# A change to a kernel

A Trainium2 kernel in raw Bass. Each change is traced through the code before it is run; then its result is given, and at the end why.

## The inputs

From the reference program:

~~~python
kernel_name = 'mk_gnn_ffn_d2_gnn_r8_45d8c4'
~~~

The reference program's inputs, by name, type and shape:

~~~text
x: float32 [6250, 256]
src: int32 [100000]
dst: int32 [100000]
edge_type_8: int32 [100000]
L0_gnn_W: float32 [8, 256, 256]
L0_gnn_attn_src: float32 [8, 32]
L0_gnn_attn_dst: float32 [8, 32]
L0_ffn_router_w: float32 [32, 256]
L0_ffn_router_b: float32 [32]
L0_ffn_W1: float32 [32, 256, 64]
L0_ffn_b1: float32 [32, 64]
L0_ffn_W2: float32 [32, 64, 256]
L0_ffn_b2: float32 [32, 256]
L1_gnn_weight: float32 [256, 256]
L1_gnn_attn_l: float32 [4, 64]
L1_gnn_attn_r: float32 [4, 64]
L1_ffn_Wr: float32 [256, 8]
L1_ffn_br: float32 [8]
L1_ffn_ln_g: float32 [8, 256]
L1_ffn_ln_b: float32 [8, 256]
L1_ffn_W1: float32 [8, 256, 1024]
L1_ffn_b1: float32 [8, 1024]
L1_ffn_W2: float32 [8, 1024, 256]
L1_ffn_b2: float32 [8, 256]
~~~

## The kernel

This version passes the check below. Parts that the changes do not touch are left out, as marked.

~~~python
import concourse.bass as bass
from concourse import mybir
from contextlib import ExitStack
F32 = mybir.dt.float32
I32 = mybir.dt.int32
F16 = mybir.dt.float16
BF16 = mybir.dt.bfloat16
ALU = mybir.AluOpType
ACT = mybir.ActivationFunctionType
AX = mybir.AxisListType
P = 128
N = 6250
D = 256
DC = D // P
NT = -(-N // P)
TAIL = N - (NT - 1) * P
NPAD = NT * P
E = 100000
R, H0, HD0 = 8, 8, 32
H1, HD1 = 4, 64
E0, F0 = 32, 64
E1, F1 = 8, 1024
EPS = 1e-5
W0 = D + H0
G = 2
GE = G * P
GROUPS0 = (E + NT * (GE - 1)) // GE + 1
SG = 4
STEPS0 = -(-GROUPS0 // SG)
ST = SG * G
WK = P // H0
WS0 = WK // SG
WIN0 = -(-STEPS0 // WS0)
STEPS = WIN0 * WS0
GT = WIN0 * WK
GC = -(-(GT + 1) // P)
RING = 10
LAG = 2 * WS0
K18 = WK + 2
MW = GE + 4
XW = D + 2
NOWHERE = float(1 << 20)
BITS = 64
assert BITS ** SG <= 1 << 24 and NT <= BITS
assert WS0 == 4 and GROUPS0 <= STEPS0 * SG <= GT and GC * P >= GT
class Chain:
    def __init__(self, eng, sem):
        self.eng, self.sem, self.n = eng, sem, 0
    def link(self, ins):
        ins.then_inc(self.sem, 1)
        self.n = self.n + 1
        self.eng.wait_ge(self.sem, self.n)
class Count:
    def __init__(self, stage, name, ahead):
        self.sem, self.ahead = stage.sem(name), ahead
    def start(self, eng):
        eng.sem_inc(self.sem, self.ahead)
    def done(self, eng, t):
        eng.wait_ge(self.sem, t + 1 + self.ahead)
    def slot(self, eng, t):
        eng.wait_ge(self.sem, t + 1)
class Landed:
    def __init__(self, stage, name, slots, dmas=1):
        self.sems, self.step = [stage.sem(f"{name}{u}") for u in range(slots)], 16 * dmas
    def start(self, eng):
        for sem in self.sems:
            eng.sem_inc(sem, self.step)
    def slot(self, eng, i, u):
        eng.wait_ge(self.sems[u], (i + 1) * self.step)
    def all(self, eng, n):
        for u, sem in enumerate(self.sems):
            eng.wait_ge(sem, ((n - u + len(self.sems) - 1) // len(self.sems) + 1) * self.step)
class Stage:
    def __init__(self, nc, name):
        self.nc, self.name, self.ctx, self.sems = nc, name, ExitStack(), []
    def __enter__(self):
        return self
    def __exit__(self, *a):
        self.ctx.close()
        if self.sems:
            self.nc.clear_and_free_semaphores(self.sems)
            self.nc.all_engine_barrier()
    def sb(self, name, shape, dt=F32, side="left"):
        return self.ctx.enter_context(self.nc.sbuf_tensor(f"{self.name}_{name}", shape, dt, side=side))
    def banks(self, n=8):
        return [self.ctx.enter_context(self.nc.psum_tensor(f"{self.name}_bank{i}", [P, 512], F32)) for i in range(n)]
    def sem(self, name):
        self.sems.append(self.nc.alloc_semaphore(f"{self.name}_{name}"))
        return self.sems[-1]
    def block(self):
        return self.ctx.enter_context(self.nc.Block())
def col(ap, start, size=1):
    out = ap[:, start:start + size] if isinstance(start, int) else ap[:, bass.ds(start, size)]
    if size == 1 and len(ap.shape) > 2:
        names = " ".join("abcd"[: len(ap.shape) - 2])
        out = out.rearrange(f"p o {names} -> p (o {names})")
    return out
def flat(ap):
    names = " ".join("abcd"[: len(ap.shape) - 1])
    return ap.rearrange(f"p {names} -> p ({names})")
def rows(ap, start, size):
    return ap[start:start + size, :] if isinstance(start, int) else ap[bass.ds(start, size), :]
def tiles(eng, n, unroll, body, base=0):
    with eng.Fori(0, n // unroll) as i:
        for u in range(unroll):
            body(i * unroll + u, u)
    for t in range(n - n % unroll, n):
        body(t, t % unroll)
def turns(eng, n, unroll, body):
    with eng.Fori(0, n // unroll) as i:
        for u in range(unroll):
            body(i, u)
    for u in range(n % unroll):
        body(n // unroll, u)
def rounds(eng, n, unroll, body):
    for u in range(unroll):
        body(0, u)
    with eng.Fori(1, n // unroll) as i:
        for u in range(unroll):
            body(i, u)
    for u in range(n % unroll):
        body(n // unroll, u)
class Norm:
# ... lines 124 to 199 left out
def relation_rows(nc, a, k):
    with Stage(nc, "rows") as s:
        bank = s.banks()
# ... lines 203 to 205 left out
        iota_i, col_i = s.sb("iota_i", [P, GE], I32), s.sb("col_i", [P, 1], I32)
        lane = s.sb("lane", [P, GE])
        wn = s.sb("w_natural", [P, R, DC, D])
        ablk = s.sb("attn_blocks", [P, DC, 2 * H0])
        HW, CW = R * W0, R * W0 + R * H0
# ... lines 211 to 216 left out
        hb = s.sb("h_rows", [P, 2, R, W0])
        ends_i, ends_f = s.sb("line_end_i", [1, 2, 2 * GE], I32), s.sb("row_zero", [1, GE])
# ... lines 219 to 221 left out
        win = s.sb("window", [NT, 2, GE], I32)
# ... lines 223 to 226 left out
        g_row, g_dst = s.sb("group_rows", [P, GC, GE], I32), s.sb("group_dst", [P, GC, GE], I32)
        valid = s.sb("valid", [P, GC, GE])
        node, local16 = s.sb("node", [P, GC, GE]), s.sb("local16", [P, GC, GE], BF16)
        turned = s.sb("to_turn", [P, 3, GC, GE])
        type_i = g_dst
        MC0 = 4
        seen, mask = s.sb("node_rows", [P, MC0, GE]), s.sb("masks", [P, MC0, 3, MW])
# ... lines 234 to 254 left out
        def w_turned(n, r):
            return (wcat[n][:, :, r * W0:r * W0 + D], bank[2 + r % 4][:, :].rearrange("p (c o) -> p c o", c=DC))
        def v_turned(n, i):
            c, j = divmod(i, 2)
            to = wcat[n][:, c, HW:CW].rearrange("p (r h) -> p r h", r=R) if j else wcat[n][:, c, 0:HW].rearrange("p (r w) -> p r w", r=R)[:, :, D:W0]
# ... lines 260 to 262 left out
        def vectors(eng, j, name):
            eng.wait_ge(cleared, 1)
            with nc.allow_non_contiguous_dma(reason="attention vectors, one word a lane"):
                for h in range(H0):
                    p0 = h * HD0 % P
                    eng.dma_start(ablk[p0:p0 + HD0, h * HD0 // P, j * H0 + h:j * H0 + h + 1],
                                  a[name][h:h + 1, :].rearrange("a b -> b a")).then_inc(attn_in, 16)
        @block.gpsimd
        def _(pool):
            nc.gpsimd.memset(ablk[:, :, :], 0.0).then_inc(cleared, 1)
            nc.gpsimd.memset(k.x[:, NT - 1, :], 0.0).then_inc(cleared, 1)
            nc.gpsimd.iota(ends_i[:, 0, :], [[N * R // (2 * GE), 2 * GE]], base=0, channel_multiplier=0).then_inc(cleared, 1)
            nc.gpsimd.memset(ends_i[:, 1, :], 1 << 20).then_inc(cleared, 1)
            nc.gpsimd.memset(ends_f[:, :], -2.0).then_inc(cleared, 1)
            nc.gpsimd.iota(iota_i[:, :], [[1, GE]], base=0, channel_multiplier=0).then_inc(iotas, 1)
# ... lines 278 to 292 left out
            for n in range(WIN0 // MC0):
# ... lines 294 to 297 left out
                for w in range(MC0):
                    g0 = 1 + (n * MC0 + w) * WK
                    pool.dma_start(seen[:, w, :], k.node_tab[g0:g0 + WK, :].rearrange("g (o e) -> g o e", o=1).broadcast_to([WK, H0, GE])).then_inc(seen_in, 16)
# ... lines 301 to 304 left out
                parts = [(mask[:, :, 0, 1:GE], d[:, :, 1:GE], d[:, :, 0:GE - 1])] + [
                    (mask[:, :, 1 + j, 0:GE], d, d[:, :, e:e + 1].broadcast_to([P, MC0, GE])) for j, e in enumerate((0, GE - 1))]
# ... lines 307 to 315 left out
        def _(sp):
# ... lines 317 to 323 left out
            with nc.allow_non_contiguous_dma(reason="the first edge of each run of 128, attention vectors"):
# ... lines 325 to 333 left out
                sp.dma_start(first[:, :], line(k.first_s).broadcast_to([NT, NF])).then_inc(first_in, 16)
# ... lines 335 to 340 left out
                for t in range(NT):
# ... lines 342 to 360 left out
                    if t == 23:
# ... lines 362 to 364 left out
                        sp.dma_start(lst[:, :], nt[:, :, GE - 1]).then_inc(ends_in, 16)
                        sp.dma_start(prv[:, :], k.node_tab[0:GT, :].rearrange("(w g) e -> w g e", g=WK)[:, :, GE - 1]).then_inc(ends_in, 16)
# ... lines 367 to 412 left out
        def _(v):
# ... lines 414 to 448 left out
            def cuts():
                v.wait_ge(wins, 32)
                for j in range(2):
                    ch.link(nc.vector.tensor_scalar(junk[0:NT, 0:GE], win[:, j, :], lim[:, j:j + 1], 0.0, ALU.is_lt, ALU.add, accum_out=cut[:, j:j + 1]))
                ch.link(nc.vector.tensor_tensor(cut[:, :], cut[:, :], pos[:, :], ALU.add))
                ch.link(nc.vector.tensor_tensor(need[:, :], cut[:, 1:2], cut[:, 0:1], ALU.subtract))
                ch.link(nc.vector.tensor_scalar(need[:, :], need[:, :], float(GE - 1), None, ALU.add))
                ch.link(nc.vector.tensor_copy(need_i[:, :], need[:, :]))
                ch.link(nc.vector.tensor_scalar(need_i[:, :], need_i[:, :], GE.bit_length() - 1, None, ALU.arith_shift_right))
                ch.link(nc.vector.tensor_copy(need[:, :], need_i[:, :]))
                v.sem_inc(need_ok, 1)
            def block_lines():
                v.wait_ge(start_ps, 1)
                ch.link(nc.vector.tensor_copy(bl[:, 0:1], bank[7][0:NT, 0:1]))
                ch.link(nc.vector.scalar_tensor_tensor(bl[:, 1:2], bl[:, 0:1], float(-GE), cut[:, 0:1], ALU.mult, ALU.add))
# ... lines 464 to 467 left out
            def groups():
# ... lines 469 to 477 left out
                ch.link(nc.vector.scalar_tensor_tensor(got[:, 1, :], grp[:, :], float(GE), got[:, 1, :], ALU.mult, ALU.add))
# ... lines 479 to 545 left out
            def turn5():
# ... lines 547 to 554 left out
                h3 = lambda t: t.rearrange("w (o c) -> w o c", o=1).broadcast_to([WIN0, H0, WK])
# ... lines 556 to 646 left out
def attend0(nc, a, k):
    with Stage(nc, "sum") as s:
        bank = s.banks()
        pick_b, side_b, w_b, sum_b = bank[0:2], bank[2], bank[3], bank[4:8]
        DVE, PE = mybir.EngineType.DVE, mybir.EngineType.PE
        ring = s.sb("ring", [P, RING * ST, W0])
        near, far = s.sb("local_rows", [P, 2, ST * P], BF16), s.sb("distance", [P, ST * P], BF16)
        off = s.sb("distance_by_lane", [P, ST * P], BF16)
        hotT, hot = s.sb("one_hot_T", [P, 2, ST, P], F16), s.sb("one_hot", [P, 3, ST, P])
        minus, unit = s.sb("minus_col", [P, 1]), s.sb("pick_unit", [P, 1])
        rel, kept, part = s.sb("relation", [P, 2, ST, R]), s.sb("kept_relation", [P, ST, R * H0]), s.sb("dst_part", [P, ST, H0])
        score = s.sb("score", [P, 2, G, WK, H0])
        raw, seg, diff, ex = (s.sb(n, [P, GE]) for n in ("raw", "segment_max", "under_max", "exp"))
        mask, gate = s.sb("masks", [P, 2, 3, MW]), s.sb("gates", [1, 2, 4, H0, K18])
        ends = s.sb("ends", [1, 2, H0, K18])
        S = H0 * K18 + 2
        links = s.sb("links", [1, 2 * S])
        carry, carry_c = s.sb("carry", [1, 2, WK, H0]), s.sb("carry_col", [P, 2])
        top, drop, fade = (s.sb(n, [1, H0]) for n in ("top", "drop", "fade"))
        gain = s.sb("gain", [P, H0])
# ... lines 667 to 670 left out
        turn_at = {(w + 1) * WS0: w for w in range(WIN0)}
        ends_at, carry_at, weigh_at, fade_at = ({n + later: w for n, w in turn_at.items()} for later in range(1, 5))
        assert LAG == 2 * WS0 and RING >= LAG + 2
# ... lines 674 to 678 left out
        hot_ok, msg_ok, summed, added = (s.sem(n) for n in ("one_hot_ready", "messages_ready", "summed", "added"))
        score_ps, raw_ok, seg_ok, ends_ps, ends_ok, linked, carry_ok, carry_ps, carry_c_ok, max_ok, diff_ok, exp_ok, w_ps, w_ok = (s.sem(n) for n in (
            "scores_turned", "raw_ready", "segment_max_ready", "ends_in_psum", "ends_ready", "ends_linked", "carry_ready", "carry_in_psum", "carry_columns_ready",
            "max_carried", "under_max_ready", "exp_ready", "weights_in_psum", "weights_ready"))
        low_ok, top_ok, drop_ok, fade_ok, less_ok, gain_ps, gain_ok, faded = (s.sem(n) for n in (
# ... lines 684 to 687 left out
        def _(pool):
            nc.gpsimd.memset(zero[:, :], 0.0).then_inc(zero_ok, 1)
            for n in range(STEPS0):
                if n >= RING:
                    pool.wait_ge(summed, (n - RING + 1) * SG)
                for t in range(n * ST, (n + 1) * ST):
                    nc.gpsimd.indirect_dma_start(ring[:, t % (RING * ST), :], None, k.h_tab,
                                                 bass.IndirectOffsetOnAxis(k.edge_row[:, t:t + 1], 0)).then_inc(gathered[n % RING], 16)
        @block.sync
        def _(sp):
            def near_load(n):
                sp.dma_start(near[:, n % 2, :], k.local_tab[n * SG:(n + 1) * SG, :].rearrange("(o g) e -> o (g e)", o=1).broadcast_to([P, ST * P])).then_inc(near_in[n % 2], 16)
# ... lines 700 to 708 left out
            for n in range(STEPS0 - 2):
                sp.wait_ge(far_ok, n + 1)
                near_load(n + 2)
                w = (n - 9) // WS0
                if n >= 9 and n % WS0 == 1 and w + 2 < WIN0:
                    sp.wait_ge(diff_ok, w + 1)
                    tables(w + 2)
            for w in range((STEPS0 - 3 - 9) // WS0 + 1, WIN0 - 2):
                sp.wait_ge(diff_ok, w + 1)
                tables(w + 2)
            sp.wait_ge(zeroed, 32)
        @block.scalar
        def _(act):
            act.wait_ge(minus_ok, 2)
            def turn(n):
                p = n % 2
                act.wait_ge(near_in[p], 16 * (n // 2 + 1))
                if n:
                    act.wait_ge(turned, n)
                nc.scalar.activation(far[:, :], near[:, p, :], ACT.Abs, bias=minus[:, 0:1]).then_inc(far_ok, 1)
                act.wait_ge(far_ok, n + 1)
                if n >= 2:
                    act.wait_ge(picked, n - 1)
                nc.scalar.activation(flat(hotT[:, p, :, :]), far[:, :], ACT.Relu, scale=-1.0 / DS, bias=unit[:, 0:1]).then_inc(turned, 1)
            def one_hot(m):
                if m:
                    act.wait_ge(hot_ok, m)
                for u in range(ST):
                    last = nc.scalar.activation(off[:, u * P:(u + 1) * P], k.iota[:, :], ACT.Abs, bias=k.minus_local[:, m * ST + u:m * ST + u + 1])
                last.then_inc(off_ok, 1)
                act.wait_ge(off_ok, m + 1)
                if m >= 3:
                    act.wait_ge(summed, (m - 2) * SG)
                nc.scalar.activation(flat(hot[:, m % 3, :, :]), off[:, :], ACT.Relu, scale=-1.0, bias=k.ones[:, 0:1]).then_inc(hot_ok, 1)
            def exps(w):
                act.wait_ge(drop_ok, w + 1)
                nc.scalar.activation(fade[:, :], drop[:, :], ACT.Exp).then_inc(fade_ok, 1)
                act.wait_ge(diff_ok, w + 1)
                nc.scalar.activation(ex[:, :], diff[:, :], ACT.Exp).then_inc(exp_ok, 1)
            def weights(w):
                act.wait_ge(w_ps, w + 1)
                at = w * WS0 % RING
                whole = min(WS0, RING - at)
                for at, first, steps in ((at, 0, whole), (0, whole, WS0 - whole)):
                    if steps:
                        last = nc.scalar.activation(ring[:, at * ST:(at + steps) * ST, D:W0], w_b[:, first * ST * H0:(first + steps) * ST * H0].rearrange("p (t h) -> p t h", h=H0), ACT.Copy)
                last.then_inc(w_ok, 1)
            turn(0)
            turn(1)
            for n in range(STEPS0 + LAG):
                if n in weigh_at:
                    exps(weigh_at[n])
                if n + 2 < STEPS0:
                    turn(n + 2)
                if 0 <= n - LAG + 1 < STEPS0:
                    one_hot(n - LAG + 1)
                if n in weigh_at:
                    weights(weigh_at[n])
        @block.vector
        def _(v):
            nc.vector.tensor_scalar(minus[:, :], k.col[:, :], -1.0, None, ALU.mult).then_inc(minus_ok, 1)
            nc.vector.memset(unit[:, :], 1.0 / DS).then_inc(minus_ok, 1)
            nc.vector.memset(ends[:, :, :, :], 0.0)
            nc.vector.memset(links[:, :], 0.0)
            nc.vector.memset(score[:, :, :, :, :], 0.0)
            nc.vector.memset(k.acc[:, :, :], 0.0).then_inc(cleared, 1)
            v.wait_ge(cleared, 1)
            lane8 = k.iota[:, 0:R].rearrange("p (o r) -> p o r", o=1).broadcast_to([P, ST, R])
            spread = lambda t, n, w: t[:, n * ST:(n + 1) * ST].rearrange("p (t o) -> p t o", o=1).broadcast_to([P, ST, w])
            def relation(n):
                nc.vector.tensor_tensor(rel[:, n % 2, :, :], spread(k.type_f, n, R), lane8, ALU.is_equal).then_inc(rel_ok, 1)
            def keep(n):
                v.wait_ge(picked, n + 1)
                v.wait_ge(rel_ok, n + 1)
                if n == 0:
                    v.wait_ge(zeroed, 32)
                nc.vector.tensor_tensor(kept[:, :, :].rearrange("p t (r h) -> p t r h", r=R), pick_b[n % 2][:, :].rearrange("p (t r h) -> p t r h", t=ST, r=R),
                                        rel[:, n % 2, :, :].rearrange("p t (r o) -> p t r o", o=1).broadcast_to([P, ST, R, H0]), ALU.mult).then_inc(kept_ok, 1)
            def reduce(n):
                v.wait_ge(kept_ok, n + 1)
                nc.vector.reduce_sum(part[:, :, :], kept[:, :, :].rearrange("p t (r h) -> p t h r", r=R), AX.X).then_inc(part_ok, 1)
            def add_src(n):
                v.wait_ge(gathered[n % RING], (n // RING + 1) * ST * 16)
                v.wait_ge(part_ok, n + 1)
                o, z = n % WS0 * SG, n % RING * ST
                nc.vector.tensor_tensor(score[:, n // WS0 % 2, :, o:o + SG, :], part[:, :, :].rearrange("p (g j) h -> p j g h", j=G),
                                        ring[:, z:z + ST, D:W0].rearrange("p (g j) h -> p j g h", j=G), ALU.add).then_inc(scored, 1)
            def messages(m, half):
# ... lines 797 to 803 stand in the diff
                if g:
                    v.wait_ge(added, g)
                nc.vector.tensor_tensor(col(k.acc, b), sum_b[g % SG][:, 0:W0], col(k.acc, b), ALU.add).then_inc(added, 1)
            def leaky(w):
                v.wait_ge(score_ps, w + 1)
                if w:
                    v.wait_ge(exp_ok, w)
                nc.vector.tensor_scalar(diff[:, :], side_b[:, 0:GE], 0.2, None, ALU.mult).then_inc(low_ok, 1)
                v.wait_ge(low_ok, w + 1)
                nc.vector.tensor_tensor(raw[:, :], side_b[:, 0:GE], diff[:, :], ALU.max).then_inc(raw_ok, 1)
            def max_forward(w):
                v.wait_ge(tables_in[w % 2], (w // 2 + 1) * 32)
                v.wait_ge(raw_ok, w + 1)
                nc.vector.tensor_tensor_scan(seg[:, :], mask[:, w % 2, 0, 0:GE], raw[:, :], 0.0, ALU.mult, ALU.max).then_inc(seg_ok, 1)
            def max_backward(w):
                v.wait_ge(seg_ok, w * 2 + 1)
                nc.vector.tensor_tensor_scan(seg[:, ::-1], mask[:, w % 2, 0, GE:0:-1], seg[:, ::-1], 0.0, ALU.mult, ALU.max).then_inc(seg_ok, 1)
            def row_ends(w):
                v.wait_ge(ends_ps, w + 1)
                if w:
                    v.wait_ge(linked, w * 2)
                nc.vector.tensor_copy(ends[:, 0, :, 0:1], by_head(forward)[:, :, WK:WK + 1])
                nc.vector.tensor_copy(ends[:, :, :, 1:WK + 1], side_b[0:1, 0:2 * P].rearrange("o (j c h) -> o j h c", j=2, h=H0)).then_inc(ends_ok, 1)
            def link(w):
                v.wait_ge(ends_ok, w + 1)
                g, e = (t.rearrange("o j h c -> o j (h c)") for t in (gate[:, w % 2, 0:2], ends[:, :, :, :]))
                nc.vector.tensor_tensor_scan(forward, g[:, 0, :], e[:, 0, :], 0.0, ALU.mult, ALU.max).then_inc(linked, 1)
                nc.vector.tensor_tensor_scan(back[:, ::-1], g[:, 1, ::-1], e[:, 1, ::-1], 0.0, ALU.mult, ALU.max).then_inc(linked, 1)
            def carry_over(w):
                v.wait_ge(linked, w * 2 + 2)
                nc.vector.tensor_tensor(carry[:, :, :, :].rearrange("o j c h -> o j h c"), met, gate[:, w % 2, 2:4, :, 0:WK], ALU.mult).then_inc(carry_ok, 1)
            def new_top(w):
                v.wait_ge(carry_ok, w + 1)
                nc.vector.tensor_tensor(top[:, :], carry[:, 0, 0, :], by_head(back)[:, :, 1], ALU.max).then_inc(top_ok, 1)
                v.wait_ge(top_ok, w + 1)
                nc.vector.tensor_tensor(drop[:, :], carry[:, 0, 0, :], top[:, :], ALU.subtract).then_inc(drop_ok, 1)
            def carry_columns(w):
                v.wait_ge(carry_ps, w + 1)
                nc.vector.tensor_copy(carry_c[:, :], side_b[:, 2 * P:2 * P + 2]).then_inc(carry_c_ok, 1)
            def under_max(w):
                v.wait_ge(carry_c_ok, w + 1)
                for j in range(2):
                    nc.vector.scalar_tensor_tensor(seg[:, :], mask[:, w % 2, 1 + j, 0:GE], carry_c[:, j:j + 1], seg[:, :], ALU.mult, ALU.max).then_inc(max_ok, 1)
                    v.wait_ge(max_ok, w * 2 + j + 1)
                v.wait_ge(raw_ok, w + 1)
                nc.vector.tensor_tensor(diff[:, :], raw[:, :], seg[:, :], ALU.subtract).then_inc(diff_ok, 1)
            def less_one(w):
                v.wait_ge(fade_ok, w + 1)
                nc.vector.tensor_scalar(fade[:, :], fade[:, :], -1.0, None, ALU.add).then_inc(less_ok, 1)
            def rescale(w, b):
                v.wait_ge(gain_ps, w + 1)
                if w:
                    v.wait_ge(added, w * WK)
                nc.vector.tensor_scalar(gain[:, :], w_b[:, GE:GE + H0], 1.0, None, ALU.add).then_inc(gain_ok, 1)
                v.wait_ge(gain_ok, w + 1)
                to = col(k.acc, b)
                nc.vector.tensor_tensor(to[:, D:W0], to[:, D:W0], gain[:, :], ALU.mult)
                rows_ = to[:, 0:D].rearrange("p (h d) -> p h d", h=H0)
                nc.vector.tensor_tensor(rows_, rows_, gain[:, :].rearrange("p (h o) -> p h o", o=1).broadcast_to([P, H0, HD0]), ALU.mult).then_inc(faded, 1)
                v.wait_ge(faded, w + 1)
            new = None
            for n in range(STEPS0 + LAG + 1):
                m = n - LAG
                scoring, adding, late = n < STEPS0, 0 <= m < STEPS0, 0 < m <= STEPS0
                old = new
                new = unpacked(nc, DVE, k.blocks[0:1, m:m + 1], BITS, SG, NT - 1) if adding else None
                if scoring:
                    relation(n)
                if adding:
                    messages(m, 0)
                if late:
                    add(m * SG - 4, old[0])
                if adding:
                    messages(m, 1)
                if late:
                    add(m * SG - 3, old[1])
                if scoring:
                    keep(n)
                if late:
                    add(m * SG - 2, old[2])
                if scoring:
                    reduce(n)
                if late:
                    add(m * SG - 1, old[3])
                if n in fade_at:
                    rescale(fade_at[n], new[0])
                if scoring:
                    add_src(n)
                if n in turn_at:
                    leaky(turn_at[n])
                    max_forward(turn_at[n])
                    max_backward(turn_at[n])
                if n in ends_at:
                    row_ends(ends_at[n])
                    link(ends_at[n])
                    carry_over(ends_at[n])
                    new_top(ends_at[n])
                if n in carry_at:
                    carry_columns(carry_at[n])
                    under_max(carry_at[n])
                if n in weigh_at:
                    less_one(weigh_at[n])
        @block.tensor
        def _(pe):
            def pick(n):
                b = unpacked(nc, PE, k.blocks[0:1, n:n + 1], BITS, SG, NT - 1)
                pe.wait_ge(turned, n + 1)
                if n >= 2:
                    pe.wait_ge(kept_ok, n - 1)
                for u in range(ST):
                    for j, part_ in enumerate(k.dst_half):
                        last = nc.tensor.matmul(pick_b[n % 2][:, u * R * H0:(u + 1) * R * H0], hotT[:, n % 2, u, :], col(part_, b[u // G]), start=(j == 0), stop=(j == 1))
                last.then_inc(picked, 1)
            def total(m, j):
                g = m * SG + j
                pe.wait_ge(hot_ok, m + 1)
                pe.wait_ge(msg_ok, m * 2 + j // 2 + 1)
                if g >= SG:
                    pe.wait_ge(added, g - SG + 1)
                for u in range(G):
                    t = j * G + u
                    last = nc.tensor.matmul(sum_b[j][:, 0:W0], hot[:, m % 3, t, :], ring[:, m % RING * ST + t, :], start=(u == 0), stop=(u == G - 1))
                last.then_inc(summed, 1)
            def turn_scores(w):
                pe.wait_ge(scored, min((w + 1) * WS0, STEPS0))
                if w:
                    pe.wait_ge(carry_c_ok, w)
                for j in range(G):
                    last = nc.tensor.transpose(side_b[:, j * P:(j + 1) * P], score[:, w % 2, j, :, :].rearrange("p g h -> p (g h)"), k.ident[:, :])
                last.then_inc(score_ps, 1)
            def turn_ends(w):
                pe.wait_ge(seg_ok, w * 2 + 2)
                nc.tensor.transpose(side_b[0:1, 0:P], seg[:, GE - 1:GE], k.ident[:, :])
                nc.tensor.transpose(side_b[0:1, P:2 * P], seg[:, 0:1], k.ident[:, :]).then_inc(ends_ps, 1)
            def turn_carry(w):
                pe.wait_ge(carry_ok, w + 1)
                for j in range(2):
                    last = nc.tensor.transpose(side_b[:, 2 * P + j:2 * P + j + 1], carry[:, j, :, :].rearrange("o c h -> o (c h)"), k.ident[0:1, 0:1])
                last.then_inc(carry_ps, 1)
            def turn_weights(w):
# ... lines 944 to 949 stand in the diff
            def spread_fade(w, m):
                pe.wait_ge(less_ok, w + 1)
                pe.wait_ge(w_ok, w + 1)
                pe.wait_ge(hot_ok, m + 1)
                nc.tensor.matmul(w_b[:, GE:GE + H0], hot[0:1, m % 3, 0, :], fade[0:1, :], start=True, stop=True).then_inc(gain_ps, 1)
            pick(0)
            for n in range(STEPS0 + LAG):
                m = n - LAG
                adding = 0 <= m < STEPS0
                if n in turn_at:
                    turn_scores(turn_at[n])
                if n in ends_at:
                    turn_ends(ends_at[n])
                if n in carry_at:
                    turn_carry(carry_at[n])
                if n in fade_at:
                    spread_fade(fade_at[n], m)
                if adding:
                    total(m, 0)
                    total(m, 1)
                if n + 1 < STEPS0:
                    pick(n + 1)
                if n in weigh_at:
                    turn_weights(weigh_at[n])
                if adding:
                    total(m, 2)
                    total(m, 3)
def unpacked(nc, eng, ap, bits, n, top):
    word = registers(nc, eng, ap, bits ** n - 1)[0]
    width = bits.bit_length() - 1
    return [((word >> (width * j)) & (bits - 1)).with_bounds(min_val=0, max_val=top) for j in range(n)]
def route_tiles(experts, top, step=P):
    return (N * top + experts * (step - 1)) // step
class Route:
    def __init__(self, nc, s, k, experts, top, spare=0, step=P, least=0):
        self.nc, self.k, self.K, self.top, self.least = nc, k, experts, top, least
        self.step, self.shift = step, step.bit_length() - 1
        self.tiles = route_tiles(experts, top, step) + spare
        self.place = [s.sb(f"place{j}", [P, NT]) for j in range(top)]
        self.expert = s.sb("expert", [1, self.tiles], I32)
    def work_in(self, s, bank):
        experts, top, self.bank = self.K, self.top, bank
        K, T = experts, self.tiles
        self.logits = s.sb("logits", [P, NT, K])
        self.pick = [s.sb(f"pick{j}", [P, NT, K]) for j in range(top)]
        self.best = [s.sb(f"best{j}", [P, NT]) for j in range(top)]
        self.at = s.sb("at", [P, NT])
        self.work = s.sb("work", [P, NT, K])
        self.mask = self.logits
        self.reset = self.work[:, :, :].rearrange("p t e -> p (t e)").rearrange("p (e t) -> p e t", e=K)
        self.number, self.total = s.sb("number", [P, K]), s.sb("total", [P, K, NT])
        self.running = s.sb("running", [P, K, NT])
        self.count, self.start_row, self.count_i = s.sb("count", [P, K]), s.sb("start_row", [P, K]), s.sb("count_i", [P, K], I32)
        self.valid = s.sb("valid", [P, 1])
        self.tile_row_i, self.tile_row = s.sb("tile_row_i", [1, T], I32), s.sb("tile_row", [1, T])
        self.tile_cmp, self.expert_f = s.sb("tile_cmp", [1, T, K]), s.sb("expert_f", [1, T])
        self.iotas, self.picked, self.counted = s.sem("route_iotas"), s.sem("picked"), s.sem("counted")
        self.per = NT * K // 4 if NT * K > 512 else NT * K
        self.chunks = NT * K // self.per
        assert self.per <= 512 and self.chunks * self.per == NT * K
    def pool(self):
        nc = self.nc
        nc.gpsimd.iota(self.tile_row_i[:, :], [[self.step, self.tiles]], base=0, channel_multiplier=0).then_inc(self.iotas, 1)
    def choose(self, v, ch, t0=0, t1=NT):
        nc, K, n = self.nc, self.K, t1 - t0
        b3 = lambda x: x.rearrange("p (t o) -> p t o", o=1).broadcast_to([P, n, K])
        bk = lambda x: x.rearrange("p (o e) -> p o e", o=1).broadcast_to([P, n, K])
        logits, work, at = self.logits[:, t0:t1, :], self.work[:, t0:t1, :], self.at[:, t0:t1]
        if t0 == 0:
            ch.link(nc.vector.tensor_copy(self.number[:, :], self.k.iota[:, 0:K]))
        for j in range(self.top):
            best, pick = self.best[j][:, t0:t1], self.pick[j][:, t0:t1, :]
            ch.link(nc.vector.reduce_max(best, logits, AX.X))
            ch.link(nc.vector.tensor_tensor(work, logits, b3(best), ALU.is_equal))
            ch.link(nc.vector.scalar_tensor_tensor(work, work, -1000.0, bk(self.number[:, :]), ALU.mult, ALU.add))
            ch.link(nc.vector.tensor_reduce(at, work, AX.X, ALU.min))
            ch.link(nc.vector.scalar_tensor_tensor(pick, bk(self.number[:, :]), -1000.0, b3(at), ALU.add, ALU.is_equal))
            if j + 1 < self.top:
                ch.link(nc.vector.scalar_tensor_tensor(logits, pick, -3e38, logits, ALU.mult, ALU.add))
    def vector(self, v, ch):
        nc, K = self.nc, self.K
        v.wait_ge(self.iotas, 1)
        ch.link(nc.vector.tensor_scalar(self.valid[:, :], self.k.col[:, :], float(TAIL), None, ALU.is_lt))
        ch.link(nc.vector.tensor_copy(self.mask[:, :, :], self.pick[0][:, :, :]))
        for j in range(1, self.top):
            ch.link(nc.vector.tensor_tensor(self.mask[:, :, :], self.mask[:, :, :], self.pick[j][:, :, :], ALU.add))
        ch.link(nc.vector.tensor_scalar(self.mask[:, NT - 1, :], self.mask[:, NT - 1, :], self.valid[:, 0:1], None, ALU.mult))
        v.sem_inc(self.picked, 1)
        ch.link(nc.vector.tensor_copy(self.tile_row[:, :], self.tile_row_i[:, :]))
        v.wait_ge(self.counted, 1)
        w = flat(self.work[:, :, :])
        for n in range(self.chunks):
            ch.link(nc.vector.tensor_copy(w[:, n * self.per:(n + 1) * self.per], self.bank[4 + n][:, 0:self.per]))
        ch.link(nc.vector.tensor_copy(self.total[:, :, :], self.work[:, :, :].rearrange("p t e -> p e t")))
        ch.link(nc.vector.memset(self.reset, 1.0))
        ch.link(nc.vector.memset(self.reset[:, :, 0:1], 0.0))
        ch.link(nc.vector.tensor_tensor_scan(flat(self.running[:, :, :]), flat(self.reset), flat(self.total[:, :, :]), 0.0, ALU.mult, ALU.add))
        ch.link(nc.vector.tensor_scalar(self.count[:, :], self.running[:, :, NT - 1], float(self.least), float(self.step - 1), ALU.max, ALU.add))
        ch.link(nc.vector.tensor_copy(self.count_i[:, :], self.count[:, :]))
        ch.link(nc.vector.tensor_scalar(self.count_i[:, :], self.count_i[:, :], self.shift, self.shift, ALU.arith_shift_right, ALU.logical_shift_left))
        ch.link(nc.vector.tensor_copy(self.count[:, :], self.count_i[:, :]))
        ch.link(nc.vector.tensor_tensor_scan(self.start_row[:, :], self.count[:, :], self.count[:, :], 0.0, ALU.add, ALU.bypass))
        ch.link(nc.vector.tensor_tensor(self.start_row[:, :], self.start_row[:, :], self.count[:, :], ALU.subtract))
        ch.link(nc.vector.tensor_tensor(self.running[:, :, :], self.running[:, :, :], self.total[:, :, :], ALU.subtract))
        sr = self.start_row[:, :].rearrange("p (e o) -> p e o", o=1).broadcast_to([P, K, NT])
# ... lines 1055 to 1062 left out
        T = self.tiles
        ch.link(nc.vector.tensor_tensor(self.tile_cmp[:, :, :], self.tile_row[:, :].rearrange("p (t o) -> p t o", o=1).broadcast_to([1, T, K]),
                                        self.start_row[0:1, :].rearrange("p (o e) -> p o e", o=1).broadcast_to([1, T, K]), ALU.is_ge))
# ... lines 1066 to 1094 left out
    def slots(self, v, ch):
# ... lines 1096 to 1107 left out
        T = self.slot_tiles
# ... lines 1109 to 1118 left out
    def slot_lanes(self, act):
        T = self.slot_tiles
# ... lines 1121 to 1126 left out
    def slot_codes(self, out):
        T = self.slot_tiles
# ... lines 1129 to 1137 left out
def moe0(nc, a, k):
    with Stage(nc, "moe0") as s:
        bank = s.banks()
# ... lines 1141 to 1146 left out
        T = route.tiles
        tile_rows = s.sb("slot_rows", [P, T + 4], I32)
        hot = [flat(r[:, :, :])[:, 0:w].bitcast(BF16).rearrange("p (b m l) -> p b m l", b=2, m=4) for r, w in ((route.total, 4 * P), (route.running, 8 * (T + 4)))]
        route.slots_in(s, T + 4, *hot)
# ... lines 1151 to 1194 left out
        def _(sp):
# ... lines 1196 to 1216 left out
            sp.dma_start(flat(b2[:, :, :]), v.broadcast_to([P, v.shape[1]])).then_inc(loaded_b, 16)
# ... lines 1218 to 1223 left out
        def _(act):
            act.dma_start(rw_n[:, :], a["L0_ffn_router_w"]).then_inc(router, 16)
            act.dma_start(rb[:, :], a["L0_ffn_router_b"].rearrange("(o e) -> o e", o=1).broadcast_to([P, E0])).then_inc(router, 16)
# ... lines 1227 to 1229 left out
            act.dma_start(flat(b1[:, :, :]), v.broadcast_to([P, v.shape[1]])).then_inc(loaded, 16)
# ... lines 1231 to 1258 left out
        def _(v):
            ch = Chain(v, dve)
            ch.link(nc.vector.tensor_scalar(den, k.acc[:, :, D:W0], 1e-12, None, ALU.add))
            ch.link(nc.vector.reciprocal(den, den))
            def finish(t):
                if t < NT:
                    m = k.x[:, t, :].rearrange("p (h d) -> p h d", h=H0)
                    nc.vector.tensor_tensor(m, m, den[:, t, :].rearrange("p (h o) -> p h o", o=1).broadcast_to([P, H0, HD0]), ALU.mult).then_inc(mean_ok, 1)
# ... lines 1267 to 1283 left out
            def logits(c):
                v.wait_ge(lg_ps, (c + 1) * CH)
                nc.vector.tensor_tensor(route.logits[:, c * CH:(c + 1) * CH, :], bank[2 + c % 2][:, 0:CH * E0].rearrange("p (t e) -> p t e", t=CH),
                                        rb[:, :].rearrange("p (o e) -> p o e", o=1).broadcast_to([P, CH, E0]), ALU.add).then_inc(lg_ok, 1)
# ... lines 1288 to 1338 left out
        def _(pe):
# ... lines 1340 to 1378 left out
            def four(n, i, half):
# ... lines 1380 to 1386 left out
                for u in range(4):
                    y_add.slot(pe, n + u)
                    turn(i + half, 4 * (1 - half) + u)
# ... lines 1390 to 1398 left out
            with pe.Fori(0, T // 8) as i:
                for half in range(2):
                    four(i * 8 + half * 4, i, half)
# ... lines 1402 to 1441 left out
def attend1(nc, a, k):
    with Stage(nc, "gnn1") as s:
        bank = s.banks()
# ... lines 1445 to 1502 left out
        def _(sp):
# ... lines 1504 to 1512 left out
            sp.dma_start(br[:, :], a["L1_ffn_br"].rearrange("(o e) -> o e", o=1).broadcast_to([P, E1])).then_inc(router, 16)
# ... lines 1514 to 1602 left out
        def _(v):
# ... lines 1604 to 1649 left out
            def weigh(n):
# ... lines 1651 to 1656 left out
                nc.vector.tensor_tensor(a4, a4, mx[:, 0:m].rearrange("p (u o) -> p u o", o=1).broadcast_to([P, m, H1]), ALU.subtract).then_inc(al_ok, 1)
            def attend(n):
# ... lines 1659 to 1661 left out
                nc.vector.tensor_tensor(prod[:, 0:m], g4[:, :, 0:D].rearrange("p u (h d) -> p u h d", h=H1),
                                        ex[:, 0:m, :].rearrange("p u (h o) -> p u h o", o=1).broadcast_to([P, m, H1, HD1]), ALU.mult).then_inc(used, 1)
# ... lines 1664 to 1667 left out
                ch.link(nc.vector.tensor_tensor(red[:, 0:m, :], red[:, 0:m, :], mx[:, 0:m].rearrange("p (u o) -> p u o", o=1).broadcast_to([P, m, HD1]), ALU.mult))
                x4 = k.x[:, n * 4:n * 4 + m, :].rearrange("p u (h d) -> p u h d", h=H1)
                nc.vector.tensor_tensor(x4, x4, red[:, 0:m, :].rearrange("p u (o d) -> p u o d", o=1).broadcast_to([P, m, H1, HD1]), ALU.add).then_inc(x_ok, 1)
# ... lines 1671 to 1720 left out
            for c, (t0, t1) in enumerate(parts):
                part, half = slice(t0, t1), min(t0 + 4, t1)
# ... lines 1723 to 1729 left out
                normals(t0, half)
# ... lines 1731 to 1734 left out
                if half < t1:
                    normals(half, t1)
# ... lines 1737 to 1747 left out
                nc.vector.tensor_tensor(route.logits[:, part, :], bank[6 + c % 2][:, 0:(t1 - t0) * E1].rearrange("p (t e) -> p t e", e=E1),
                                        br[:, :].rearrange("p (o e) -> p o e", o=1).broadcast_to([P, t1 - t0, E1]), ALU.add).then_inc(lg_ok, 1)
# ... lines 1750 to 1829 left out
def experts1(nc, a, k):
    with Stage(nc, "moe1") as s:
        bank = s.banks()
        Q = MC // 2
        route, DVE, PE, SC = k.route1, mybir.EngineType.DVE, mybir.EngineType.PE, mybir.EngineType.Activation
# ... lines 1835 to 1858 left out
        def _(sp):
# ... lines 1860 to 1863 left out
            sp.dma_start(flat(b2[:, :, :]), v.broadcast_to([P, v.shape[1]])).then_inc(b2_in, 16)
# ... lines 1865 to 1939 left out
        def _(v):
# ... lines 1941 to 1976 left out
            def result(i, u, e):
                y_ps.done(v, i * 2 + u)
                nc.vector.scalar_tensor_tensor(y[:, u], bank[6 + u][:, :].rearrange("p (h f) -> p h f", h=2), 1.0 / (HS * WS),
                                               col(b2, e).rearrange("p (o f) -> p o f", o=1).broadcast_to([P, 2, D]), ALU.mult, ALU.add).then_inc(y_ok.sem, 1)
# ... lines 1981 to 2060 left out
def build(nc, a):
    k = Kept()
    k.row_s = nc.dram_tensor("row_line", [E + 2 * GE], I32).ap()
    k.dst_s = nc.dram_tensor("dst_line", [E + 2 * GE], I32).ap()
    k.first_s = nc.dram_tensor("first_dst", [E // P], I32).ap()
    k.block_tab = nc.dram_tensor("block_tab", [GC * P], F32).ap()
    k.local_tab = nc.dram_tensor("local_tab", [GC * P, GE], BF16).ap()
    k.node_tab = nc.dram_tensor("node_tab", [1 + GC * P, GE], F32).ap()
    k.mask_tab = nc.dram_tensor("mask_tab", [WIN0, P, 3, MW], F32).ap()
    k.gate_tab = nc.dram_tensor("gate_tab", [WIN0, 4, H0, K18], F32).ap()
    k.h_tab = nc.dram_tensor("h_tab", [NPAD * R, W0], F32).ap()
# ... lines 2072 to 2076 left out
    with Stage(nc, "all") as s:
        k.iota, k.ident, k.before, k.ones = (s.sb(n, [P, P]) for n in ("iota", "ident", "before", "ones"))
        k.col = s.sb("col", [P, 1])
        k.route1 = Route(nc, s, k, E1, 2, SPARE, B1, 1)
        with Stage(nc, "nodes") as n:
            k.acc, k.stats = n.sb("acc", [P, NT, W0]), n.sb("stats", [P, NT, 6])
# ... lines 2083 to 2119 left out
~~~

## The check

Each version is built for the chip and then run in the instruction-level simulator with its race detector on. The run must end, and the outputs must be finite and agree with the reference within bounds. A version can fail by a data race, a semaphore race, a deadlock, NaN or inf, wrong values, a read of memory that it has not written, or a refusal by the build. The simulator fills memory that was never written with NaN and refuses most reads of bytes that still belong to an earlier tile. The race detector takes semaphore waits and drains, with what follows from them, as order. Queue order serves between TensorE's matmuls and transposes, except in the row-tile case below; on another engine it does not order a compute instruction's write after an earlier compute instruction's read, whatever the distance. It also counts as data races, when nothing orders them, two engines on one PSUM bank and 32-partition quadrant, reads included; two matmuls from different row tiles of one tiling mode into one bank and quadrant; and two Pool instructions in which different Q7 cores both read or both write the same 16 partitions, the cores being counted from each operand's start partition. A wait on an engine's compute instruction covers its earlier compute instructions. Most reads of SBUF or PSUM bytes last written under another tensor's name are refused, padding included.

## Change 1, to the kernel above

~~~diff
--- before.py
+++ after.py
@@ -797,7 +797,8 @@
                 v.wait_ge(w_ok, m // WS0 + 1)
                 t0 = m % RING * ST + half * ST // 2
                 to = ring[:, t0:t0 + ST // 2, 0:D].rearrange("p t (h d) -> p t h d", h=H0)
-                by = ring[:, t0:t0 + ST // 2, D:W0].rearrange("p t (h o) -> p t h o", o=1).broadcast_to([P, ST // 2, H0, HD0])
+                c0 = (m % WS0 * ST + half * ST // 2) * H0
+                by = w_b[:, c0:c0 + ST // 2 * H0].rearrange("p (t h o) -> p t h o", h=H0, o=1).broadcast_to([P, ST // 2, H0, HD0])
                 nc.vector.tensor_tensor(to, to, by, ALU.mult).then_inc(msg_ok, 1)
             def add(g, b):
                 v.wait_ge(summed, g + 1)
@@ -944,6 +945,7 @@
                 pe.wait_ge(exp_ok, w + 1)
                 if w:
                     pe.wait_ge(gain_ok, w)
+                    pe.wait_ge(msg_ok, min(w * WS0, STEPS0) * 2)
                 for j in range(G):
                     last = nc.tensor.transpose(w_b[:, 0:GE].rearrange("p (g j h) -> p j g h", j=G, h=H0)[:, j], ex[:, j * P:(j + 1) * P], k.ident[:, :])
                 last.then_inc(w_ps, 1)
~~~

### Trace

1. The diff, hunk by hunk.
- Hunk 1, `messages`: `by` moves from `ring[..., D:W0]` in SBUF to `w_b`, which is `bank[3]` in PSUM, at start column `c0`. The DVE instruction and its `msg_ok` increment stay.
- Hunk 2, `turn_weights`: PE additionally waits `msg_ok` for `min(w * WS0, STEPS0) * 2` when `w` is not 0.

2. Indices of `c0`. Constants: SG=4, G=2, ST=8, WS0=4, H0=8, GE=256, WK=16. The transposes write `w_b[:, 0:GE]` as `(g j h)`, so group g, side j, head h sits at 16g+8j+h = 8t+h with t=2g+j. ACT reads the same bank as `(t h)`, starting at `first * ST * H0`.
- m=0, half 0: c0=0, columns 0 to 31.
- m=2, half 1: c0=(16+4)*8=160, columns 160 to 191.
- m=3, half 1: c0=224, ending at 256.
- m=4: back to 0, now for window 1.

The copy in `weights` puts step m's weights at ring slot m%10, so old and new `by` hold equal values. `(t h o)` with h=8, o=1 gives t=4, and the broadcast is [P,4,8,32], matching `to`.

3. Operand legality. `to` is SBUF fp32 and `by` is PSUM fp32: one PSUM tensor input, which the PSUM page of the Trainium skill permits on VectorE. The output stays in SBUF. All 256 columns are written by two transposes before `w_ps`; `weights` waits `w_ps`, and `messages` waits `w_ok` for m//4+1. The bytes are therefore written before they are read.

4. Does the added PE wait hang? `turn_weights(w)` runs at n=4w+7.
- w=1: n=11, m=3, wait `msg_ok` >= 8, meaning `messages(3,1)`. DVE issues that at n=11 after `add(8)`, which waits `summed` 9, produced by `total(2,0)` in PE iteration 10. `messages(3,*)` waits `w_ok` 1, from window 0. Nothing there needs the PE work that follows `turn_weights(1)`.
- A middle window, w=5: n=27, m=19, wait 40, meaning `messages(19,1)`, with the same predecessors.
- Last window: 4w is below STEPS0, because WIN0 is the ceiling of STEPS0/4. The count can be reached.

No cycle appears. The new wait also orders every window w-1 read of `w_b` before the window w transposes overwrite it.

5. Other writers of bank 3. `spread_fade(w, m)` executes a matmul into `w_b[:, GE:GE + H0]`: different columns, but the same bank and all four quadrants. Its waits are `less_ok` w+1, `w_ok` w+1 and `hot_ok` m+1. Is it ordered against the new reads?
- Keys of `fade_at` are 4(w+1)+4, so w=0 runs at n=8, with m=0.
- DVE at n=8 runs `messages(0,0)` and `messages(0,1)`, each waiting only `w_ok` 1, then reading `w_b` columns 0 to 31 and 32 to 63.
- PE at n=8 runs `spread_fade(0,0)` before `total(0,0)`. `less_ok` 1 comes from `less_one(0)` at DVE n=7, before these messages. `w_ok` and `hot_ok` are ACT increments that follow from no message of step 0. The first PE wait on `msg_ok` is in `total(0,0)`, after the matmul.
- In the other direction, DVE waits `gain_ps` only in `rescale`, after both messages of that step.

Neither order is imposed. The same holds at w=5: n=28, m=20, where PE has seen `msg_ok` only up to `messages(19,1)`. The next window repeats it.

6. The PSUM page states that TensorE and VectorE on one bank and quadrant collide even at disjoint columns. The old `by` was in SBUF, so DVE touched bank 3 only in `rescale`, behind `gain_ps`. Now two reads per window are exposed.

7. Remaining reads of the bank. `messages(1,0)` onward follow `rescale(0)`, whose `gain_ps` wait orders them after the matmul; the following transposes are held by the new wait. ACT's copy in `weights(w)` ends before `w_ok`, so ACT and DVE reads do not overlap within a window. For the next window ACT waits `w_ps`, which follows the new `msg_ok` wait. These close.

8. Weighing. Values, shapes and liveness hold. The unordered pair `spread_fade(w, 4w)` against `messages(4w, 0)` and `messages(4w, 1)` on bank 3 exists from window 0 on every schedule. The added wait protects against the transposes, not against this matmul. The forecast is a PSUM bank race at the first fade.

Verdict before the run: it fails with a data race (chance of passing: 4 in 100).

### Result

The version failed with a data race.

~~~text
PsumBankConflict: PSUM bank conflict (core 0): DVE READ(sum_bank3) and the earlier PE WRITE(sum_bank3) both use PSUM bank 3, partitions 0-31, and nothing orders them: the earlier instruction is PE instruction #1815 and engine DVE is only synchronized with PE instructions through #1812.
Prior Instruction I-18380 :  PE Matmult wait:S[sum_one_hot_ready]>=1 out=[dt.float32@sum_bank3_set+256:[[512, 128], [1, 8]]] in=[dt.float32@sum_fade_set:[[8, 1], [1, 8]], dt.float32@sum_one_hot_set:[[3072, 1], [1, 128]]] start_tensor_calc=True stop_tensor_calc=True tile_size=(32, 128) tile_position=(0, 0)  update:S[sum_gain_in_psum]++1
Current Instruction I-9295 : DVE TensorTensor wait:S[sum_weights_ready]>=1 out=[dt.float32@sum_ring_set:[[21120, 128], [264, 4], [1, 256]]] in=[dt.float32@sum_ring_set:[[21120, 128], [264, 4], [1, 256]], dt.float32@sum_bank3_set:[[512, 128], [1, 32], [0, 32]]] op=AluOpType.mult  update:S[sum_messages_ready]++1
~~~

## Trying a fix

Step 5 found it: PE instruction #1815 is `spread_fade(0, 0)` writing `sum_bank3` from column 256, and the DVE read is `messages(0, 0)` at column 0, covered only through #1812. The repair must hold the matmul until both messages of step m have read `w_b`.

~~~diff
--- before.py
+++ after.py
@@ -952,4 +952,5 @@
             def spread_fade(w, m):
                 pe.wait_ge(less_ok, w + 1)
+                pe.wait_ge(msg_ok, m * 2 + 2)
                 pe.wait_ge(w_ok, w + 1)
                 pe.wait_ge(hot_ok, m + 1)
~~~

With m = 4w the matmul follows `messages(m, 1)`; later messages follow `rescale`, which waits `gain_ps`. The risk is a cycle, but before `messages(m, 1)` DVE needs only `w_ok` and, through `add(m * SG - 4, old[0])`, `total(m - 1, 0)`, which PE issued one iteration earlier. The largest m stays below STEPS0, so the count is reached. The transposes and the ACT copies are already ordered. A pass is likely. Chance of passing: 91 in 100.

The patched version passed the check.

The pass confirms that with the added wait the version builds, runs to its end and agrees with the reference; it was not run on a chip. The patch cures the fault: the reads of `messages(m, 0)` and `messages(m, 1)` now come before the matmul. Holding the matmul is not the only repair, though: a wait on `gain_ps` before `messages(m, 0)` at each fade step would give the opposite order, since `spread_fade` waits for no message of step m; that was not run. It gives up an overlap: at each fade step `total(m, 0)`, queued behind `spread_fade`, can no longer run beside `messages(m, 1)`.

## Why change 1 failed

The rule that decides comes from the check and the PSUM page of the Trainium skill: two engines on one bank and 32-partition quadrant need an order, even at disjoint columns. Results on a chip could be wrong too: that page measures `PSUM_COLLISION` and wrong read data when such accesses overlap. Whether these two overlap in time on a chip was not tested.

The trace in hindsight. Steps 5 and 6 decided it, and both hold. The failing run confirms window 0, half 0. The second half and later windows, such as w=5 with n=28 and m=20, follow from the code and are not named in its message. The patched version keeps the wait that step 4 examined and ran to its end, which bears out that this wait causes no deadlock.

To carry over. When an operand moves from SBUF into a PSUM bank, list every other engine's access to that bank in the same 32-partition quadrants, disjoint columns included, and check that each pair is ordered, one way or the other. A wait that protects the bytes being read does not by itself order accesses to the rest of the bank.
